# A change to a kernel

A Trainium2 kernel in raw Bass. Each change is traced through the code before it is run; then its result is given, and at the end why.

## The inputs

The reference program's inputs, by name, type and shape:

~~~text
L0_attn_hidden_states: float32 [8, 512, 256]
L0_attn_Wq: float32 [256, 256]
L0_attn_Wk: float32 [256, 256]
L0_attn_Wv: float32 [256, 256]
L0_attn_Wb: float32 [4, 256]
L0_attn_conv_q: float32 [256, 4]
L0_attn_conv_k: float32 [256, 4]
L0_attn_conv_v: float32 [256, 4]
L0_attn_fir_s: float32 [4, 64, 3]
L0_attn_fir_m: float32 [4, 64, 15]
L0_attn_fir_l: float32 [4, 64, 63]
L0_attn_gate_w: float32 [4, 5, 256]
L0_attn_gate_b: float32 [4, 5]
L0_attn_log_temp: float32 [4, 1]
L0_attn_eps_param: float32 [4, 1]
L0_attn_norm_w: float32 [64]
L0_attn_Wo: float32 [256, 256]
L0_ffn_weight: float32 [256, 256]
L0_ffn_aux_weight1: float32 [256, 256]
L0_ffn_aux_weight2: float32 [256, 256]
L0_ffn_bias: float32 [256]
L1_attn_Wq: float32 [256, 1024]
L1_attn_bq: float32 [1024]
L1_attn_Wkv: float32 [256, 256]
L1_attn_bkv: float32 [256]
L1_attn_Wo: float32 [1024, 256]
L1_ffn_Wr: float32 [48, 256]
L1_ffn_W1: float32 [48, 4, 256, 256]
L1_ffn_b1: float32 [48, 4, 256]
L1_ffn_W2: float32 [48, 4, 256, 64]
L1_ffn_b2: float32 [48, 4, 64]
L2_attn_Wq: float32 [256, 256]
L2_attn_Wk: float32 [256, 256]
L2_attn_Wv: float32 [256, 256]
L2_attn_Wo: float32 [256, 256]
L2_attn_q_scale: float32 [16]
L2_attn_k_scale: float32 [16]
L2_ffn_w_gate: int32 [768, 256]
L2_ffn_w_up: int32 [768, 256]
L2_ffn_w_down: int32 [256, 768]
L3_attn_W_in: float32 [1024, 256]
L3_attn_W_conv: float32 [512, 1, 4]
L3_attn_b_conv: float32 [512]
L3_attn_W_xproj: float32 [48, 512]
L3_attn_W_dt: float32 [512, 16]
L3_attn_b_dt: float32 [512]
L3_attn_A_log: float32 [512, 16]
L3_attn_D: float32 [512]
L3_attn_W_out: float32 [256, 512]
L3_ffn_w_router: float32 [256, 8]
L3_ffn_w1: float32 [8, 256, 512]
L3_ffn_w3: float32 [8, 256, 512]
L3_ffn_w2: float32 [8, 512, 256]
L3_ffn_ws1: float32 [256, 512]
L3_ffn_ws3: float32 [256, 512]
L3_ffn_ws2: float32 [512, 256]
~~~

## The kernel

This version passes the check below. Parts that the changes do not touch are left out, as marked.

~~~python
from contextlib import ExitStack
import math
import numpy as np
import concourse.bass as bass
from concourse import mybir
P = 128
NB = 8
L = 512
D = 256
NT = L // P
KD = D // P
EPS = 1e-5
# ... lines 13 to 21 left out
class Scope:
# ... lines 23 to 29 left out
    def sb(self, name, shape, dt=F32):
        return self.ctx.enter_context(self.nc.sbuf_tensor(f"{self.stage}_{name}", shape, dt))
    def ps(self, name, shape, dt=F32):
        return self.ctx.enter_context(self.nc.psum_tensor(f"{self.stage}_{name}", shape, dt))
# ... lines 34 to 38 left out
        engines = (self.nc.sync, self.nc.scalar, self.nc.vector, self.nc.tensor, self.nc.gpsimd)
# ... lines 40 to 80 left out
        last = nc.vector.bn_stats(n.stat[:, t, :], n.x[:, t, :])
    link(last)
    for t in range(NT):
        last = nc.vector.bn_aggr(n.mv[:, t, :], n.stat[:, t, :])
# ... lines 85 to 94 left out
def norm_in_tensor(nc, pe, n, xT_ps, ident):
    for t in range(NT):
        pe.wait_ge(n.xn_ready, t + 1)
        for k in range(KD):
            last = nc.tensor.transpose(xT_ps[k][:, t * P:(t + 1) * P], n.xn[:, t, k * P:(k + 1) * P], ident[:, :])
# ... lines 100 to 106 left out
        last = nc.vector.bn_stats(n.ystat[:, t, :], y(t))
    link(last)
    for t in range(NT):
        last = nc.vector.bn_aggr(n.ymv[:, t, :], n.ystat[:, t, :])
# ... lines 111 to 152 left out
def first_norm(nc, sc, n, src, c, xT_ps, dch, y):
    with nc.Block() as block:
# ... lines 155 to 168 left out
        def _(pe):
            norm_in_tensor(nc, pe, n, xT_ps, c.ident)
# ... lines 171 to 176 left out
def constants(nc, ctx):
    c = Consts()
    c.seams = ExitStack()
    c.ident = ctx.enter_context(nc.sbuf_tensor("ident", [P, P], F32))
# ... lines 181 to 188 left out
    with nc.Block() as block:
        @block.gpsimd
        def _(pool):
            nc.gpsimd.memset(c.ident[:, :], 0.0)
# ... lines 193 to 199 left out
            for ident in (c.ident, c.ident16):
                nc.gpsimd.affine_select(out=ident[:, :], in_=ident[:, :], compare_op=ALU.not_equal, fill=1.0,
# ... lines 202 to 211 left out
def seam_buffers(nc, c):
# ... lines 213 to 218 left out
    (c.lead_in, c.lead_var, c.lead_spread, c.lead_done, c.carry_raw, c.carry_x_in, c.carry_var, c.carry_spread, c.carry_scaled,
     c.carry_whole, c.carry_kept) = (
        ctx.enter_context(nc.semaphore(s)) for s in (
# ... lines 222 to 233 left out
        last = nc.vector.bn_stats(c.lead_stat[:, t, :], c.lead[:, t, :])
    link(last)
    for t in range(NT):
        last = nc.vector.bn_aggr(c.lead_mv[:, t, :], c.lead_stat[:, t, :])
# ... lines 238 to 246 left out
        last = nc.vector.tensor_scalar(c.lead[:, t, :], c.lead[:, t, :], c.lead_mv[:, t, 0:1], c.lead_rstd[:, t:t + 1],
                                       ALU.subtract, ALU.mult)
# ... lines 249 to 254 left out
        last = nc.vector.bn_stats(c.carry_stat[:, t, :], c.carry[:, t, :])
    link(last)
    for t in range(NT):
        last = nc.vector.bn_aggr(c.carry_mv[:, t, :], c.carry_stat[:, t, :])
# ... lines 259 to 268 left out
        last = nc.vector.tensor_scalar(c.carry[:, t, :], c.carry[:, t, :], c.carry_mv[:, t, 0:1], c.carry_rstd[:, t:t + 1],
                                       ALU.subtract, ALU.mult)
# ... lines 271 to 281 left out
        last = nc.vector.bn_stats(n.stat[:, t, :], n.x[:, t, :])
    link(last)
    for t in range(NT):
        last = nc.vector.bn_aggr(n.mv[:, t, :], n.stat[:, t, :])
# ... lines 286 to 299 left out
def stage_tanh_mlp(nc, w, src, dst, c):
# ... lines 301 to 304 left out
    with Scope(nc, "mlp") as sc:
# ... lines 306 to 330 left out
        with nc.Block() as block:
# ... lines 332 to 453 left out
            def _(pe):
                def turn(b):
# ... lines 456 to 458 left out
                    for k in range(KD):
                        for t in range(NT):
                            last = nc.tensor.transpose(pX[k][:, t * P:(t + 1) * P], xn[:, t, k * P:(k + 1) * P], c.ident[:, :])
# ... lines 462 to 522 left out
def stage_int_swiglu(nc, w, src, dst, c):
# ... lines 524 to 529 left out
    before = c.seam
    seam = c.open_seam(rows_of(src)[NB - 1], rows_of(dst)[NB - 1], 2)
    PIECES = 3
    with Scope(nc, "isw") as sc:
# ... lines 534 to 568 left out
        with nc.Block() as block:
# ... lines 570 to 712 left out
            def _(pe):
                def turn(b):
# ... lines 715 to 720 left out
                    for k in range(KD):
                        for t in range(NT):
                            last = nc.tensor.transpose(pX[k][:, t * P:(t + 1) * P], rows_in[:, t, k * P:(k + 1) * P], c.ident[:, :])
# ... lines 724 to 794 left out
def stage_moe_top2(nc, w, src, dst, c):
# ... lines 796 to 809 left out
    before = c.seam
    with Scope(nc, "top2") as sc:
# ... lines 812 to 845 left out
        bank = [sc.ps(f"bank{k}", [P, L]) for k in range(8)]
# ... lines 847 to 875 left out
        with nc.Block() as block:
# ... lines 877 to 1101 left out
            def _(pe):
# ... lines 1103 to 1118 left out
                for b in range(NB):
# ... lines 1120 to 1128 left out
                    for t in range(NT):
                        for k in range(KD):
                            last = nc.tensor.transpose(bank[2 * (b % 2) + k][:, t * P:(t + 1) * P],
                                                       rows_of_batch[:, t, k * P:(k + 1) * P], c.ident[:, :])
# ... lines 1133 to 1166 left out
                def turn_x(j):
# ... lines 1168 to 1172 left out
                    for k in range(KD):
                        last = nc.tensor.transpose(bank[5][:, k * P:(k + 1) * P], xg[:, j % XRING, k * P:(k + 1) * P],
                                                   c.ident[:, :])
                    last.then_inc(z["xg_ps"], 1)
                def turn_h(j):
# ... lines 1178 to 1180 left out
                    for m in range(JH):
                        last = nc.tensor.transpose(bank[4][:, m * P:(m + 1) * P], g[:, j % 2, m * P:(m + 1) * P],
                                                   c.ident[:, :])
# ... lines 1184 to 1294 left out
def stage_mqa(nc, w, src, dst, c):
# ... lines 1296 to 1308 left out
    before = c.seam
    seam = c.open_seam(rows_of(src)[NB - 1], rows_of(dst)[NB - 1], NT)
    with Scope(nc, "mqa") as sc:
# ... lines 1312 to 1360 left out
        with nc.Block() as block:
# ... lines 1362 to 1546 left out
            def _(pe):
                def turn_x(b, k):
# ... lines 1549 to 1556 left out
                    for t in range(NT):
                        last = nc.tensor.transpose(pX[:, t * P:(t + 1) * P], rows_in[:, t, k * P:(k + 1) * P], c.ident[:, :])
# ... lines 1559 to 1588 left out
                def turn(n):
# ... lines 1590 to 1592 left out
                    for k in range(units[n][2] + 1):
                        last = nc.tensor.transpose(pT[n % 2][:, k * P:(k + 1) * P], prob[:, n % 4, k * P:(k + 1) * P], c.ident[:, :])
# ... lines 1595 to 1684 left out
def stage_silu_mha(nc, w, src, dst, c):
# ... lines 1686 to 1698 left out
    S = NG * NU
# ... lines 1700 to 1705 left out
    before, sums_of = c.unfinished
# ... lines 1707 to 1745 left out
    with Scope(nc, "mha") as sc:
# ... lines 1747 to 1823 left out
        with nc.Block() as block:
# ... lines 1825 to 1951 left out
            def _(dve):
# ... lines 1953 to 2050 left out
                def place_selectors():
                    dve.wait_ge(zeroed, 4)
                    for t in range(QT):
                        last = nc.vector.tensor_reduce(ssel[:, t, t:Q:QT], c.ident[:, :].rearrange("p (d h) -> p h d", d=DH),
# ... lines 2055 to 2226 left out
            def _(pe):
# ... lines 2228 to 2240 left out
                def turn_rows(b, k):
# ... lines 2242 to 2244 left out
                    for t in range(NT):
                        last = nc.tensor.transpose(out[:, t * P:(t + 1) * P], xn[:, t, k * P:(k + 1) * P], c.ident[:, :])
# ... lines 2247 to 2450 left out
def stage_mamba(nc, w, src, dst, c):
# ... lines 2452 to 2466 left out
    before = c.seam
    seam = c.open_seam(rows(src)[NB - 1], rows(dst)[NB - 1], 2)
    next_rows = dst.rearrange("b (p t) d -> b p t d", t=NT)
    with Scope(nc, "mamba") as sc:
# ... lines 2471 to 2562 left out
        with nc.Block() as block:
# ... lines 2564 to 2935 left out
            def _(pe):
# ... lines 2937 to 2940 left out
                def turn(b, k):
# ... lines 2942 to 2947 left out
                    for t in range(NT):
                        last = nc.tensor.transpose(out[:, tok(t)], rows_in[:, t, k * P:(k + 1) * P], c.ident[:, :])
# ... lines 2950 to 2987 left out
                def turn_b(b):
                    out = into(use("bc", b))
                    consumed(pe, use("xp", b))
                    for t in range(NT):
                        last = nc.tensor.transpose(out[:, t * NS:(t + 1) * NS], xdbl[0:NS, tok(t)], c.ident[0:NS, 0:NS])
                    last.then_inc(z["x_ps"], 1)
                def turn_e(b, t):
                    out = into(use("et", b, t))
                    pe.wait_ge(z["e_ready"], CT * (b + 1))
                    for ct in range(CT):
                        last = nc.tensor.transpose(out[:, ct * P:(ct + 1) * P], decay[:, ct, tok(t)], c.ident[:, :])
                    last.then_inc(z["x_ps"], 1)
                def back(o, ct):
                    out = into(use("back", o, ct))
                    pe.wait_ge(z["gated"], CT * o + ct + 1)
                    for t in range(NT):
                        last = nc.tensor.transpose(out[:, tok(t)], res[:, o % 2, t, ct * P:(ct + 1) * P], c.ident[:, :])
# ... lines 3005 to 3017 left out
                def input_of(n):
# ... lines 3019 to 3024 left out
                    for t in range(NT):
                        last = nc.tensor.transpose(pB[n % 2][:, tok(t)], dBT[:, r % RS, t, ct * P:(ct + 1) * P], c.ident[:, :])
                    last.then_inc(z["b_ps"], 1)
                def add_state(n):
# ... lines 3029 to 3032 left out
                    for t in range(NT):
                        last = nc.tensor.matmul(pY[ct][:, tok(t)], hC[:, n % RO, tok(t)], c.ident[:, :], is_transpose=True,
# ... lines 3035 to 3097 left out
            def _(pool):
# ... lines 3099 to 3149 left out
                for ct in range(CT):
                    nc.gpsimd.tensor_scalar(d_diag[:, ct, :], c.ident[:, :], d_skip[:, ct:ct + 1], None, ALU.mult)\
# ... lines 3152 to 3183 left out
def stage_expert_choice(nc, w, src, dst, c):
    E, S, _, M = w["L1_ffn_W1"].shape
# ... lines 3186 to 3201 left out
    before = c.seam
    with Scope(nc, "expert") as sc:
# ... lines 3204 to 3237 left out
        bank = [sc.ps(f"bank{k}", [P, L]) for k in range(4)]
# ... lines 3239 to 3250 left out
        with nc.Block() as block:
# ... lines 3252 to 3412 left out
            def _(pe):
                def turn_rows(b):
# ... lines 3415 to 3421 left out
                    for t in range(NT):
                        for k in range(KD):
                            last = nc.tensor.transpose(bank[2 * (b % 2) + k][:, t * P:(t + 1) * P],
                                                       rows_in[:, t, k * P:(k + 1) * P], c.ident[:, :])
# ... lines 3426 to 3444 left out
                for a in range(2):
                    for k in range(MT):
                        at = (a * MT + k) * ES
                        last = nc.tensor.transpose(bank[3][:, at:at + ES], b1r[:, a, k::MT], c.ident[0:ES, 0:ES])
                last.then_inc(z["b1_ps"], 1)
                pe.wait_ge(z["drawn"], 1)
                for g, part in enumerate((first, second)):
                    nc.tensor.transpose(bank[g][:, 0:E], vals[part, :], c.ident[part, part])
                    last = nc.tensor.transpose(bank[g][:, E:2 * E], idx_f[part, :], c.ident[part, part])
# ... lines 3454 to 3459 left out
                nc.tensor.transpose(bank[0][0:E, 0:CAP], vals_t[:, :], c.ident[:, :]).then_inc(z["top_ps"], 1)
                pe.wait_ge(z["wgt_done"], 1)
                nc.tensor.transpose(bank[1][:, 0:E], top[:, :], c.ident[0:E, 0:E]).then_inc(z["wgt_ps"], 1)
                pe.wait_ge(z["wgt_ready"], 1)
                def turn(e):
# ... lines 3465 to 3467 left out
                    for k in range(KD):
                        last = nc.tensor.transpose(bank[e % 2][:, k * P:(k + 1) * P], xg[:, e % GR, k::KD], c.ident[:, :])
# ... lines 3470 to 3548 left out
def stage_delta(nc, w, src, dst, c):
# ... lines 3550 to 3555 left out
    HF = NB // HB
    CH = P // HB
    NCH = L // CH
# ... lines 3559 to 3562 left out
    FG = D // C8
    FQ = FG // 4
# ... lines 3565 to 3575 left out
    with Scope(nc, "delta") as sc:
# ... lines 3577 to 3592 left out
        k_t = sc.sb("k_t", [P, KD, NCH, P])
        kr = sc.sb("kr", [P, NCH, D])
# ... lines 3595 to 3615 left out
        bank = [sc.ps(f"bank{k}", [P, L]) for k in range(8)]
# ... lines 3617 to 3632 left out
        S = [S_of[:, hf, :, :].rearrange("p b (k d) -> p b k d", k=KD) for hf in range(HF)]
# ... lines 3634 to 3644 left out
        kz = kr[:, :, :].rearrange("p (n b) d -> p n b d", b=HB)
# ... lines 3646 to 3658 left out
        NAMES = ("late_in", "small_in", "fir_in", "wq_in", "wk_in", "wv_in", "cleared", "setup", "bias", "f_ps", "f_sb", "h_ps", "h_sb", "h_st", "w_built", "xn_done",
                 "var_ready", "rstd_ready", "xT_ps", "xnT_ready", "proj_ps", "tap0", "conv_done", "c_ready", "sq_ready",
                 "gate_ps", "len_ps", "logit_ready", "beta_ready", "beta_st", "beta_in", "vr_ps", "vr_ready", "v_st",
                 "vn_in", "vg_ready", "gl_ps", "gl_ready", "soft_sub", "soft_exp", "soft_done", "root", "kr_ps",
                 "kr_ready", "g_ps", "g_ready", "lt_in", "lt_sum", "lt_root", "t_ready", "t_st", "pads", "vt_ps",
                 "vp_ready", "w_used", "prod_ready", "o_part", "o_st", "qk_ps", "qk_kept", "v_kept", "kr_kept", "kz_clear",
# ... lines 3665 to 3676 left out
        def chunk(t, k, ch, part=slice(0, P)):
            return t[part, k, ch, :]
        def k_of(s, part=slice(0, P)):
            ch, hf = divmod(s, HF)
            return [k_t[part, k, ch, :] if hf else early[part, ch % 3, D + k * P:D + (k + 1) * P] for k in range(KD)]
# ... lines 3682 to 3706 left out
        with nc.Block() as block:
            @block.sync
            def _(sp):
# ... lines 3710 to 3754 left out
                def keep(part):
                    to, of, first = ((0, q_t, 0), (0, q_t, 1), (D, k_t, 0), (D, k_t, 1))[part]
                    sp.dma_start(a_d.rearrange("n p x -> p n x")[:, :, to + first * P:to + (first + 1) * P], of[:, first, :, :])\
                        .then_inc(z["qk_kept"], 16)
                def keep_keys(hf, part):
                    some = slice(part * NCH // 2, (part + 1) * NCH // 2)
                    sp.dma_start(k_d[hf].rearrange("n p d -> p n d")[:, some, :], kr[:, some, :]).then_inc(z["kr_kept"], 16)
# ... lines 3762 to 3793 left out
                for hf in range(HF):
# ... lines 3795 to 3844 left out
                                     by_chunk[BETA:BETA + H, :, lanes(bb)]).then_inc(z["beta_st"], 16)
                    if hf == 0:
                        for g in range(FG - 4, FG):
                            store_table(g)
                    sp.wait_ge(z["beta_st"], 64 * (hf + 1))
                    sp.dma_start(bs[:, :, :], by_partition(b_d, hf)).then_inc(z["beta_in"], 16)
                    sp.wait_ge(z["c_ready"], PAIRS * (hf + 1))
                    sp.wait_ge(z["len_ps"], 2 * HB * (hf + 1))
                    sp.wait_ge(z["gate_ps"], HB * (hf + 1))
                    for g in range(FG):
                        n = FG * hf + g
                        if hf == 0:
                            sp.wait_ge(w_st[place[g]], 16 * (turn_of[g] + 1))
                        if n >= 3:
                            sp.wait_ge(z["w_used"], n - 2)
                        sp.dma_start(wr[:, n % 3, :], w_d[g]).then_inc(w_ld[n % 3], 16)
                        if hf == 0 and g % 8 == 4:
                            keep(g // 8)
                        if hf and g in (4, 8):
                            sp.wait_ge(z["kr_ready"], NCH // 2 * HF)
                            keep_keys(hf, g // 4 - 1)
                        if hf and g in (12, 14, 16):
                            load_early(g // 2 - 6)
                    if hf:
                        sp.wait_ge(z["kz_clear"], 1)
                        for s in range(4):
                            load_keys(s)
                    sp.wait_ge(z["t_ready"], hf + 1)
                    sp.dma_start(by_partition(t_d, hf), xt[:, :, :, :].rearrange("p q j i -> p q (j i)"))\
                        .then_inc(z["t_st"], 16)
                    if hf == 0:
                        load_x(HB)
                        load_x(HB + 1)
                    sp.wait_ge(z["t_st"], 16 * (hf + 1))
                    load_inverses(hf, 0)
                    load_inverses(hf, 1)
                    sp.wait_ge(z["o_part"], FQ * (hf + 1))
                    sp.dma_start(runs_of(o_d, hf), vn[:, :, :]).then_inc(z["o_st"], 16)
                    if hf == 0:
# ... lines 3884 to 3889 stand in the diff
                    load_rows(hf, 0)
                sp.wait_ge(z["o_st"], 16 * HF)
                for hf in range(HF):
                    load_filtered(hf, 0)
                for s in range(NS + 8):
                    ch, hf = divmod(s, HF)
                    for p in pair_at(s, 4):
                        store_tokens(p)
                        if p // HF % 2 and p // HF // 2 < NCH // 4 - 1:
                            load_rows(p % HF, p // HF // 2 + 1)
                    for p in pair_at(s, 1):
                        if p // HF % 2 and p // HF // 2 < NCH // 4 - 1:
                            load_filtered(p % HF, p // HF // 2 + 1)
                    if hf == 0 and ch + 3 < NCH:
                        load_early(ch + 3)
                    if s + 4 < HF * (NCH - 1):
                        load_keys(s + 4)
                for i in range(2):
                    sp.wait_ge(y_st[i], 64 * PAIR // 2)
            @block.vector
            def _(dve):
                link = Chain(dve, z["dch"]).link
                def stats(a):
                    dve.wait_ge(x_in[a % 2], 16 * (a // 2 + 1))
                    if a >= 2:
                        dve.wait_ge(z["xn_done"], a - 1)
                    for t in range(NT):
                        last = nc.vector.bn_stats(stat[:, a % 2, t, :], x[:, a % 2, t, :])
                    link(last)
                    for t in range(NT):
                        last = nc.vector.bn_aggr(mv[:, a % 2, t, :], stat[:, a % 2, t, :])
                    last.then_inc(z["var_ready"], 1)
                def scale(a):
                    dve.wait_ge(z["rstd_ready"], 2 * (a + 1))
                    if a >= 2:
                        dve.wait_ge(z["xT_ps"], a - 1)
                    if a == HB:
                        dve.wait_ge(z["t_st"], 16)
# ... lines 3928 to 3951 left out
                nc.vector.tensor_reduce(e8[:, :], c.ident[:, :].rearrange("p (r c) -> p c r", c=C8), AX.X, ALU.add)\
# ... lines 3953 to 3959 left out
                def reversed_taps():
                    dve.wait_ge(z["h_ps"], 1)
                    for k in range(KD):
                        for i, f in enumerate("sml"):
                            first = FIRST[f] + R - 1
                            last = nc.vector.tensor_copy(hp[:, k, first:first + TAPS[i]], h_at(k, i))
                    last.then_inc(z["h_sb"], 1)
                def biases():
                    dve.wait_ge(z["small_in"], 16 * SMALL)
                    dve.wait_ge(z["setup"], 1)
                    nc.vector.tensor_tensor(gbias[:, :], gbias[:, :], gtemp[:, :], ALU.mult).then_inc(z["bias"], 1)
                def late_scales():
                    dve.wait_ge(z["late_in"], 16 * LATE)
                    for k in range(KD):
                        nc.vector.tensor_scalar(wt["o"][:, k, :], wt["o"][:, k, :], norm_w[:, 0:1], None, ALU.mult)
                    link(nc.vector.tensor_scalar(geps[:, :], geps[:, :], 0.0, 0.2, ALU.max, ALU.min))
                    link(nc.vector.tensor_scalar(gscale[:, :], geps[:, :], -float(NG), 1.0, ALU.mult, ALU.add))
                for hf in range(HF):
                    base = HB * hf
                    rqk = rqk_of[:, hf, :, :, :]
                    stats(base)
                    if hf == 0:
                        taps()
                    scale(base)
                    if hf == 0:
                        reversed_taps()
                    for bb in range(HB):
                        a = base + bb
                        if bb + 1 < HB:
                            stats(a + 1)
                        if a == 0:
                            dve.wait_ge(z["small_in"], 16 * SMALL)
                        conv(3 * a)
                        if bb + 1 < HB:
                            scale(a + 1)
                        if a == 0:
                            biases()
                            late_scales()
                        conv(3 * a + 1)
# ... lines 3999 to 4011 stand in the diff
                        by_tile = ps[:, 0:8 * GX].rearrange("p (n x) -> p n x", x=GX)
                        if s >= 2:
                            nc.vector.tensor_scalar(rqk[:, 0, some, :], by_tile[:, :, SSQ:], 1e-6, None, ALU.add)
                            nc.vector.tensor_scalar(rqk[:, 1, some, :],
                                                    ps[:, 8 * GX:8 * (GX + H)].rearrange("p (n x) -> p n x", x=H),
                                                    1e-6, None, ALU.add)
                        nc.vector.tensor_copy(gate[:, s // 2, some, :, :],
                                              by_tile[:, :, 0:H * NG].rearrange("p n (h g) -> p n h g", h=H))\
                            .then_inc(z["gl_ready"], 1)
                    dve.wait_ge(z["g_st"], 64 * NCH // 4 * (hf + 1))
                    nc.vector.memset(vp[:, :, :, 0:PAD * HB], 0.0).then_inc(z["pads"], 1)
                    for q in range(SQ):
                        last = nc.vector.memset(flat_t(xt, q)[:, 0:CH * CH:CH + 1], 1.0)
                    link(last)
                    dve.wait_ge(z["root"], hf + 1)
                    link(nc.vector.reciprocal(rqk[:, :, :, :], rqk[:, :, :, :]))
                    flat = gate[:, :, :, :, :].rearrange("p a n h g -> p (a n h) g")
                    all_g = lambda t: t.unsqueeze(2).to_broadcast([P, 2 * NCH * H, NG])
                    per_h = lambda t: t.unsqueeze(1).unsqueeze(3).to_broadcast([P, 2 * NCH, H, NG])
                    of_h = gate[:, :, :, :, :].rearrange("p a n h g -> p (a n) h g")
                    link(nc.vector.tensor_reduce(gred[:, :], flat, AX.X, ALU.max))
                    nc.vector.tensor_tensor(flat, flat, all_g(gred[:, :]), ALU.subtract).then_inc(z["soft_sub"], 1)
                    dve.wait_ge(z["lt_in"], 16 * (hf + 1))
                    for q in range(SQ):
                        last = nc.vector.tensor_scalar(rs[:, q, :], flat_t(lt, q)[:, 0:CH * CH:CH + 1], 1e-6, None, ALU.add)
                    last.then_inc(z["lt_sum"], 1)
                    dve.wait_ge(z["lt_root"], hf + 1)
                    link(nc.vector.reciprocal(rs[:, :, :], rs[:, :, :]))
                    dve.wait_ge(z["beta_in"], 16 * (hf + 1))
                    nc.vector.scalar_tensor_tensor(ab[:, :, :], rs[:, :, :], -1.0, bs[:, :, :], ALU.mult, ALU.mult)
                    link(nc.vector.tensor_tensor(lt[:, :, :, :], lt[:, :, :, :],
                                                 rs[:, :, :].unsqueeze(3).to_broadcast([P, SQ, CH, CH]), ALU.mult))
                    link(nc.vector.tensor_tensor(lt[:, :, :, :], lt[:, :, :, :],
                                                 ab[:, :, :].unsqueeze(2).to_broadcast([P, SQ, CH, CH]), ALU.mult))
                    dve.wait_ge(z["soft_exp"], hf + 1)
                    link(nc.vector.tensor_reduce(gred[:, :], flat, AX.X, ALU.add))
                    link(nc.vector.reciprocal(gred[:, :], gred[:, :]))
                    link(nc.vector.tensor_tensor(flat, flat, all_g(gred[:, :]), ALU.mult))
                    link(nc.vector.tensor_tensor(of_h, of_h, per_h(gscale[:, :]), ALU.mult))
                    link(nc.vector.tensor_tensor(of_h, of_h, per_h(geps[:, :]), ALU.add))
                    nc.vector.tensor_tensor(rqk[:, 0, :, :], rqk[:, 0, :, :], gate[:, 1, :, :, 3], ALU.mult)\
                        .then_inc(z["soft_done"], 1)
                    def products(q):
                        n = FQ * hf + q
                        dve.wait_ge(z["w_used"], 4 * (n + 1))
                        if n >= 2:
                            dve.wait_ge(z["o_part"], n - 1)
                        for i, f in enumerate("lms"):
                            shape = dict(g=4, s=R)
                            weights = gate[:, 0, :, q // 2, i_of[f]].unsqueeze(1).unsqueeze(3).to_broadcast([P, 4, R, C8])
                            nc.vector.tensor_tensor(
                                prod[:, n % 2, i, :].rearrange("p (g s c) -> p g s c", **shape),
                                bank[3 * (n % 2) + i][:, :].rearrange("p (g s c) -> p g s c", **shape), weights, ALU.mult)\
                                .then_inc(z["prod_ready"], 1)
                    i_of = {"s": 0, "m": 1, "l": 2}
                    def substitute(j):
                        below, left = CH - 1 - j, j + 1
                        part = tmp[:, :, 0:left * below].rearrange("p q (c i) -> p q c i", i=below)
                        link(nc.vector.tensor_tensor(part, xt[:, :, 0:left, j:j + 1].to_broadcast([P, SQ, left, below]),
                                                     lt[:, :, j:j + 1, j + 1:].to_broadcast([P, SQ, left, below]), ALU.mult))
                        link(nc.vector.tensor_tensor(xt[:, :, 0:left, j + 1:], xt[:, :, 0:left, j + 1:], part, ALU.add))
                    j = 0
                    for q in range(FQ):
                        while j < min(CH - 1, 4 * (q + 1) + 3):
                            substitute(j)
                            j += 1
                        products(q)
# ... lines 4079 to 4084 stand in the diff
                    if hf == 0:
                        dve.wait_ge(early_in[ch % 3], 16 * (ch // 3 + 1))
                    dve.wait_ge(z["kq_ps"], s - 1)
                    link(nc.vector.tensor_tensor(by_head(res[:, s % 2, :]), by_head(bank[0][:, 0:D]),
                                                 rqk_of[:, hf, 1, ch, :].unsqueeze(2).to_broadcast([P, H, DH]), ALU.mult))
                    nc.vector.tensor_tensor(res[:, s % 2, :], v_of(s), res[:, s % 2, :], ALU.subtract).then_inc(z["res_ready"], 1)
                def adjusted(s):
                    dve.wait_ge(z["ua_ps"], s + 1)
                    if s >= 2:
                        dve.wait_ge(z["out_ps"], s - 1)
                    ch, hf = divmod(s, HF)
                    nc.vector.tensor_tensor(by_head(ua[:, s % 2, :]), by_head(bank[5][:, 0:D]),
                                            rqk_of[:, hf, 1, ch, :].unsqueeze(2).to_broadcast([P, H, DH]), ALU.mult)\
                        .then_inc(z["ua_ready"], 1)
                def gated(s):
                    ch, hf = divmod(s, HF)
                    p = HF * (ch // 2) + hf
                    dve.wait_ge(z["out_ps"], s + 1)
                    if p >= 4 and ch % 2 == 0:
                        dve.wait_ge(z["oT_ps"], p - 3)
                    nc.vector.tensor_tensor(by_head(og[:, p % 4, ch % 2, :]), by_head(bank[3 + hf][:, 0:D]),
                                            rqk_of[:, hf, 0, ch, :].unsqueeze(2).to_broadcast([P, H, DH]), ALU.mult)\
                        .then_inc(z["og_ready"], 1)
                def state(s):
                    hf = s % HF
                    dve.wait_ge(z["ks_ps"], s + 1)
                    dve.wait_ge(z["s_zero"], 1)
                    nc.vector.tensor_copy(S[hf][0:DH, :, :, 0:DH].rearrange("p b k d -> p (b k) d"),
                                          bank[7 if hf else 1][0:DH, :].rearrange("p (b d) -> p b d", d=DH))\
                        .then_inc(z["s_dve"], 1)
                def squares(p):
                    dve.wait_ge(z["og_sq"], p + 1)
                    nc.vector.tensor_reduce(ss[:, :], sqo[:, :, :].rearrange("p n (h d) -> p (n h) d", d=DH), AX.X, ALU.add)\
                        .then_inc(z["og_ss"], 1)
                def normalise(p):
                    dve.wait_ge(z["og_rs"], 2 * (p + 1))
                    of = og[:, p % 4, :, :].rearrange("p n (h d) -> p (n h) d", d=DH)
                    nc.vector.tensor_tensor(of, of, ss[:, :].unsqueeze(2).to_broadcast([P, 2 * H, DH]), ALU.mult)\
# ... lines 4123 to 4129 left out
                    link(last)
                    for t in range(2):
                        last = nc.vector.bn_aggr(ymv[:, t, :], ystat[:, t, :])
                    last.then_inc(z["y_var"], 1)
                for s in range(NS + 8):
                    if s == 1:
                        dve.wait_ge(z["o_part"], FQ * HF)
                    if HF <= s < NS:
                        residue(s)
                    for p in pair_at(s, 2):
                        normalise(p)
                    if s < NS:
                        adjusted(s)
                    if 1 <= s <= NS:
                        gated(s - 1)
                    for p in pair_at(s, 1):
                        squares(p)
                    for p in pair_at(s, 3):
                        out_stats(p)
                    if s < HF * (NCH - 1):
                        state(s)
            @block.scalar
            def _(act):
                def turned(a):
                    act.wait_ge(z["xT_ps"], a + 1)
                    if a >= 2:
                        act.wait_ge(z["gate_ps"], a - 1)
                    for k in range(KD):
                        last = nc.scalar.activation(xnT[:, a % 2, k, :], bank[k][:, :], ACT.Copy)
                    last.then_inc(z["xnT_ready"], 1)
                def tap0(n):
                    if n >= 2:
                        act.wait_ge(z["c_ready"], n - 1)
                    for m in range(KD):
                        act.wait_ge(z["proj_ps"], KD * n + m + 1)
                        nc.scalar.activation(acc[:, n % 2, m, :], bank[2 + 2 * (n % 2) + m][:, :], ACT.Copy,
                                             scale=wconv["qkv"[n % 3]][:, m, CONV - 1:CONV]).then_inc(z["tap0"], 1)
                def silu(n):
# ... lines 4168 to 4173 stand in the diff
                    nc.scalar.activation(out, acc[:, n % 2, :, :].rearrange("p k (n i) -> p k n i", i=CH), ACT.Silu).then_inc(z["c_ready"], 1)
                    if s < 2:
                        act.wait_ge(z["c_ready"], n + 1)
                        if a:
                            act.wait_ge(z["len_ps"], 2 * a + s - 1)
                        nc.scalar.activation(sq2[:, s, :, :].rearrange("p k (n i) -> p k n i", i=CH), out, ACT.Square).then_inc(z["sq_ready"], 1)
                def logits(a):
                    act.wait_ge(z["gate_ps"], a + 1)
                    act.wait_ge(z["len_ps"], 2 * (a + 1))
                    if a == 0:
                        act.wait_ge(z["bias"], 1)
                        act.wait_ge(z["setup"], 1)
                    nc.scalar.activation(logit[:, :, a % HB, :], bank[6][:, :].rearrange("p (n i) -> p n i", i=R),
                                         ACT.Identity, bias=gbias[:, 0:1], scale=gtemp[:, 0:1])
                    nc.scalar.activation(by_chunk[:, :, lanes(a % HB)], bank[6][:, :].rearrange("p (n i) -> p n i", i=CH),
                                         ACT.Identity, bias=gbias[:, 0:1], scale=gtemp[:, 0:1])\
                        .then_inc(z["logit_ready"], 1)
                for hf in range(HF):
                    base = HB * hf
                    rqk = rqk_of[:, hf, :, :, :]
                    turned(base)
                    if hf == 0:
                        act.wait_ge(z["small_in"], 16 * SMALL)
                        nc.scalar.activation(gtemp[:, :], gtemp[:, :], ACT.Exp, scale=-1.0).then_inc(z["setup"], 1)
                    for bb in range(HB):
                        for s in range(3):
                            n = 3 * (base + bb) + s
                            tap0(n)
                            if bb or s:
                                silu(n - 1)
                            if s == 1 and bb:
                                logits(base + bb - 1)
                            if s == 2 and bb + 1 < HB:
                                turned(base + bb + 1)
                    silu(3 * base + PAIRS - 1)
                    logits(base + HB - 1)
                    def gram_copies(i):
                        n = NCH // 4 * hf + i
# ... lines 4212 to 4236 left out
                    def regroup(q):
                        n = FQ * hf + q
# ... lines 4239 to 4245 left out
                    def filter_in(q):
                        n = FQ * hf + q
# ... lines 4248 to 4251 left out
                        nc.scalar.activation(vp[:, n % 2, :, PAD * HB:],
                                             bank[6 + n % 2][:, :].rearrange("p (g x) -> p g x", g=4), ACT.Copy)\
                            .then_inc(z["vp_ready"], 1)
# ... lines 4255 to 4260 left out
                    for q in range(2, FQ):
                        filter_in(q)
                        if q + 2 < FQ:
# ... lines 4264 to 4311 left out
            def _(pe):
                def turn(a):
# ... lines 4314 to 4316 left out
                    for t in range(NT):
                        for k in range(KD):
                            last = nc.tensor.transpose(bank[k][:, t * P:(t + 1) * P], xn[:, a % 2, t, k * P:(k + 1) * P],
                                                       c.ident[:, :])
# ... lines 4321 to 4349 left out
                for k in range(KD):
                    for i, f in enumerate("sml"):
                        last = nc.tensor.transpose(f_at(k, i)[0:TAPS[i], :], fir[f][:, k, :], c.ident[:, :])
# ... lines 4353 to 4361 left out
                for hf in range(HF):
# ... lines 4363 to 4369 left out
                        a = base + bb
                        project(3 * a)
                        if bb:
                            lengths(a - 1)
                        project(3 * a + 1)
                        project(3 * a + 2)
                        if bb + 1 < HB:
                            turn(a + 1)
                        gates(a)
                    lengths(base + HB - 1)
                    pe.wait_ge(z["c_ready"], 3 * base + PAIRS - 1)
                    pe.wait_ge(z["conv_done"], 3 * base + PAIRS - 1)
                    pe.wait_ge(z["xnT_ready"], base + HB)
                    def gram(i):
                        n = NCH // 4 * hf + i
                        if i >= 2:
                            pe.wait_ge(z["g_ready"], 2 * (n - 1))
                        for odd in range(2):
                            for t in range(4):
                                for h in range(odd, H, 2):
                                    k = chunk(k_t, h // 2, 4 * i + t, half(h))
                                    at_col = (2 * t + h // 2) * CH
                                    for bb in range(HB):
                                        last = nc.tensor.matmul(bank[2 - 2 * (n % 2) + odd][lanes(bb), at_col:at_col + CH],
                                                                k[:, lanes(bb)], k[:, lanes(bb)], start=True, stop=True)
                            last.then_inc(z["g_ps"], 1)
                    gram(0)
                    pe.wait_ge(z["c_ready"], 3 * base + PAIRS)
                    pe.wait_ge(z["conv_done"], 3 * base + PAIRS)
                    for i in range(NCH // 2):
                        n = NCH // 2 * hf + i
                        if i >= 2:
                            pe.wait_ge(z["vr_ready"], n - 1)
                        for t in range(2):
                            for k in range(KD):
                                last = nc.tensor.transpose(bank[4 + n % 2][:, t * D + k * P:t * D + (k + 1) * P],
                                                           chunk(v_t, k, 2 * i + t), c.ident[:, :])
                        last.then_inc(z["vr_ps"], 1)
# ... lines 4408 to 4422 stand in the diff
                            pe.wait_ge(z["gl_ready"], 4 * hf + s - 1)
                        for i in range(8):
                            t = 8 * (s % 2) + i
                            if s < 2:
                                last = nc.tensor.transpose(bank[2 + s % 2][:, i * GX:(i + 1) * GX],
                                                           logit[0:GX, :, :, t].rearrange("p n b -> p (n b)"),
                                                           c.ident[0:GX, 0:GX])
                            else:
                                nc.tensor.transpose(bank[2 + s % 2][:, i * GX:(i + 1) * GX], by_chunk[0:GX, t, :],
                                                    c.ident[0:GX, 0:GX])
# ... lines 4433 to 4439 stand in the diff
                    pe.wait_ge(z["vn_in"], 16 * (hf + 1))
                    def filter_turn(q):
                        n = FQ * hf + q
                        pe.wait_ge(z["vg_ready"], n + 1)
                        if q >= 2:
                            pe.wait_ge(z["vp_ready"], n - 1)
                        for i in range(4):
                            last = nc.tensor.transpose(bank[6 + n % 2][:, i * P:(i + 1) * P],
                                                       vg[:, n % 2, i, :, :].rearrange("p s c -> p (s c)"), c.ident[:, :])
                        last.then_inc(z["vt_ps"], 1)
                    def filters(q):
                        n = FQ * hf + q
                        pe.wait_ge(z["vp_ready"], n + 1)
                        if q >= 2:
                            pe.wait_ge(z["prod_ready"], 3 * (n - 1))
                        for i in range(4):
                            g = FG * hf + 4 * q + i
                            pe.wait_ge(w_ld[g % 3], 16 * (g // 3 + 1))
                            for f in "lms":
                                out = bank[3 * (n % 2) + "lms".index(f)][:, i * P:(i + 1) * P]
                                for d in range(BLOCKS[f]):
                                    at_col = WCOL[f] + d * P
                                    last = nc.tensor.matmul(out, vp[:, n % 2, i, HB * (PAD - d):HB * (PAD - d) + P],
                                                            wr[:, g % 3, at_col:at_col + P], start=(d == 0),
                                                            stop=(d == BLOCKS[f] - 1), skip_group_check=True)
                            last.then_inc(z["w_used"], 1)
                    filter_turn(0)
                    for q in range(FQ):
# ... lines 4468 to 4473 stand in the diff
                    if odd:
                        pe.wait_ge(z["qk_ps"], 2 * s + 1)
                    elif s:
                        pe.wait_ge(z["attn_raw"], s)
                    if hf == 0 and not odd:
                        pe.wait_ge(early_in[ch % 3], 16 * (ch // 3 + 1))
                    for h in range(odd, H, 2):
                        for bb in range(HB):
                            last = nc.tensor.matmul(bank[2][lanes(bb), h * CH:(h + 1) * CH], k_of(s, half(h))[h // 2][:, lanes(bb)],
                                                    q_of(s, half(h))[h // 2][:, lanes(bb)], start=True, stop=True)
                    last.then_inc(z["qk_ps"], 1)
                def state_times(s):
                    ch, hf = divmod(s, HF)
                    pe.wait_ge(z["s_dve"], s - 1)
                    pe.wait_ge(z["s_act"], s - 1)
                    for k in range(KD):
                        for bb in range(HB):
                            last = nc.tensor.matmul(bank[0][lanes(bb), k * P:(k + 1) * P], k_of(s)[k][:, lanes(bb)],
                                                    S[hf][:, bb, k, :], start=True, stop=True)
                    last.then_inc(z["kq_ps"], 1)
                    pe.wait_ge(z["og_ready"], s - 1)
                    for k in range(KD):
                        for bb in range(HB):
                            nc.tensor.matmul(bank[3 + hf][lanes(bb), k * P:(k + 1) * P], q_of(s)[k][:, lanes(bb)],
                                             S[hf][:, bb, k, :], start=(k == 0), stop=False, skip_group_check=True)
                def inverse_times(s):
                    ch, hf = divmod(s, HF)
                    if ch in (0, 4):
                        pe.wait_ge(te_in[hf][ch // 4], 64)
                    turned = min((s - 1 - 6) // 2 + 1, PAIR)
                    if turned > 0:
                        pe.wait_ge(z["oT_ready"], turned)
                    if ch:
                        pe.wait_ge(z["res_ready"], s - 1)
                    rest = res[:, s % 2, :] if ch else v_of(s)
                    for h in range(H):
                        for bb in range(HB):
                            last = nc.tensor.matmul(bank[5][lanes(bb), cols(h)], te[lanes(bb), hf, H * ch + h, :],
# ... lines 4512 to 4532 left out
                def out_turn(p):
                    pe.wait_ge(z["og_norm"], p + 1)
                    for k in range(KD):
                        for t in range(2):
                            last = nc.tensor.transpose(bank[5][:, (2 * k + t) * P:(2 * k + t + 1) * P],
                                                       og[:, p % 4, t, k * P:(k + 1) * P], c.ident[:, :])
# ... lines 4539 to 4571 left out
            def _(pool):
# ... lines 4573 to 4598 left out
                for hf in range(HF):
# ... lines 4600 to 4612 left out
                    for q in range(FQ):
                        n = FQ * hf + q
# ... lines 4615 to 4627 left out
                        if hf and q == 3:
                            pool.wait_ge(z["kr_kept"], 32 * HF)
# ... lines 4630 to 4691 left out
def chunk_masks(chunk):
# ... lines 4693 to 4696 left out
    while s < chunk:
        m.append(lower(s))
        s *= 2
    m.append(((i // chunk == j // chunk) & (i <= j)).astype(np.float32))
# ... lines 4701 to 4734 left out
~~~

## The check

Each version is built for the chip and then run in the instruction-level simulator with its race detector on. The run must end, and the outputs must be finite and agree with the reference within bounds. A version can fail by a data race, a semaphore race, a deadlock, NaN or inf, wrong values, a read of memory that it has not written, or a refusal by the build. The simulator fills memory that was never written with NaN and refuses most reads of bytes that still belong to an earlier tile. The race detector takes semaphore waits and drains, with what follows from them, as order. Queue order serves between TensorE's matmuls and transposes, except in the row-tile case below; on another engine it does not order a compute instruction's write after an earlier compute instruction's read, whatever the distance. It also counts as data races, when nothing orders them, two engines on one PSUM bank and 32-partition quadrant, reads included; two matmuls from different row tiles of one tiling mode into one bank and quadrant; and two Pool instructions in which different Q7 cores both read or both write the same 16 partitions, the cores being counted from each operand's start partition. A wait on an engine's compute instruction covers its earlier compute instructions. Most reads of SBUF or PSUM bytes last written under another tensor's name are refused, padding included.

## Change 1, to the kernel above

~~~diff
--- before.py
+++ after.py
@@ -3884,6 +3884,7 @@
                         for part in range(2):
                             some = slice(part * NCH // 2, (part + 1) * NCH // 2)
                             sp.dma_start(a_d.rearrange("n p x -> p n x")[:, some, 2 * D:], vr[:, some, :]).then_inc(z["v_kept"], 16)
+                        sp.wait_ge(z["kr_ready"], NCH // 2)
                         for part in range(2):
                             keep_keys(hf, part)
                 for hf in range(HF):
@@ -3999,13 +4000,16 @@
                         conv(3 * a + 2)
                     dve.wait_ge(z["vr_ps"], NCH // 2 * (hf + 1))
                     nc.vector.memset(xt[:, :, :, :], 0.0)
-                    for i in range(NCH // 2):
-                        n = NCH // 2 * hf + i
-                        dve.wait_ge(z["kr_ps"], n + 1)
-                        if n == NCH // 2:
-                            dve.wait_ge(z["kr_kept"], 32)
-                        nc.vector.tensor_copy(kr[:, 2 * i:2 * i + 2, :].rearrange("p n d -> p (n d)"), bank[6 + n % 2][:, :])\
-                            .then_inc(z["kr_ready"], 1)
+                    def key_rows():
+                        for i in range(NCH // 2):
+                            n = NCH // 2 * hf + i
+                            dve.wait_ge(z["kr_ps"], n + 1)
+                            if n == NCH // 2:
+                                dve.wait_ge(z["kr_kept"], 32)
+                            nc.vector.tensor_copy(kr[:, 2 * i:2 * i + 2, :].rearrange("p n d -> p (n d)"), bank[6 + n % 2][:, :])\
+                                .then_inc(z["kr_ready"], 1)
+                    if hf:
+                        key_rows()
                     for s in range(4):
                         dve.wait_ge(z["gl_ps"], 4 * hf + s + 1)
                         ps, some = bank[2 + s % 2], slice(8 * (s % 2), 8 * (s % 2) + 8)
@@ -4079,6 +4083,8 @@
                     nc.vector.tensor_tensor(xt[:, :, :, :], xt[:, :, :, :],
                                             bs[:, :, :].unsqueeze(3).to_broadcast([P, SQ, CH, CH]), ALU.mult)\
                         .then_inc(z["t_ready"], 1)
+                    if hf == 0:
+                        key_rows()
                 by_head = lambda a: a.rearrange("p (h d) -> p h d", d=DH)
                 def residue(s):
                     ch, hf = divmod(s, HF)
@@ -4168,6 +4174,7 @@
                     a, s = n // 3, n % 3
                     if n == PAIRS:
                         act.wait_ge(z["qk_kept"], 64)
+                        act.wait_ge(z["kr_ps"], NCH // 2)
                         act.wait_ge(z["o_part"], FQ)
                     act.wait_ge(z["conv_done"], n + 1)
                     out = (q_t, k_t, v_t)[s][:, :, :, lanes(a % HB)]
@@ -4408,15 +4415,18 @@
                     for i in range(1, NCH // 4):
                         gram(i)
                     pe.wait_ge(z["logit_ready"], base + HB)
-                    for i in range(NCH // 2):
-                        n = NCH // 2 * hf + i
-                        if i >= 2:
-                            pe.wait_ge(z["kr_ready"], n - 1)
-                        for t in range(2):
-                            for k in range(KD):
-                                last = nc.tensor.transpose(bank[6 + n % 2][:, t * D + k * P:t * D + (k + 1) * P],
-                                                           chunk(k_t, k, 2 * i + t), c.ident[:, :])
-                        last.then_inc(z["kr_ps"], 1)
+                    def turn_keys():
+                        for i in range(NCH // 2):
+                            n = NCH // 2 * hf + i
+                            if i >= 2:
+                                pe.wait_ge(z["kr_ready"], n - 1)
+                            for t in range(2):
+                                for k in range(KD):
+                                    last = nc.tensor.transpose(bank[6 + n % 2][:, t * D + k * P:t * D + (k + 1) * P],
+                                                               chunk(k_t, k, 2 * i + t), c.ident[:, :])
+                            last.then_inc(z["kr_ps"], 1)
+                    if hf:
+                        turn_keys()
                     pe.wait_ge(z["g_ready"], NCH // 2 * (hf + 1))
                     for s in range(4):
                         if s >= 2:
@@ -4433,7 +4443,8 @@
                                 last = nc.tensor.transpose(bank[2 + s % 2][:, 8 * GX + i * H:8 * GX + (i + 1) * H],
                                                            by_chunk[SSK:SSK + H, t, :], c.ident[SSK:SSK + H, SSK:SSK + H])
                         last.then_inc(z["gl_ps"], 1)
-                    pe.wait_ge(z["kr_ready"], NCH // 2 * (hf + 1))
+                    if hf:
+                        pe.wait_ge(z["kr_ready"], NCH // 2 * HF)
                     pe.wait_ge(z["vr_ready"], NCH // 2 * (hf + 1))
                     pe.wait_ge(z["g_ready"], NCH // 2 * (hf + 1))
                     pe.wait_ge(z["gl_ready"], 4 * (hf + 1))
@@ -4468,6 +4479,9 @@
                         if q + 1 < FQ:
                             filter_turn(q + 1)
                         filters(q)
+                    if hf == 0:
+                        pe.wait_ge(z["vp_ready"], FQ)
+                        turn_keys()
                     pe.wait_ge(z["prod_ready"], 3 * FQ * (hf + 1))
                 def scores(s, odd):
                     ch, hf = divmod(s, HF)
~~~

### Trace

1. The diff, hunk by hunk.
- SP, end of hf 0: adds `sp.wait_ge(z["kr_ready"], NCH // 2)` before `keep_keys`, which reads kr.
- DVE: the PSUM to kr copies (banks 6/7, kr_ps, kr_kept, kr_ready) become `key_rows()`, called at the old place only when hf is nonzero.
- DVE, after `t_ready`: `key_rows()` for hf 0.
- ACT, `silu` at n == PAIRS: adds a wait for kr_ps 8.
- PE: the k_t transposes become `turn_keys()`, at the old place only for hf 1.
- PE: the kr_ready wait before `filter_turn` is kept only for hf 1.
- PE, after the hf 0 filters: waits for vp_ready FQ, then calls `turn_keys()`.

2. Numbers. The definitions of HB and C8 are left out. `FG = D // C8`, the groups of 4 and the `lanes(bb)` use fit HB = 4, CH = 32, NCH = 16, HF = 2, PAIRS = 12, C8 = 8, FG = 32, FQ = 8. NCH // 2 = 8, so each half makes 8 key trips, two chunks each, filling 2*D = 512 fp32 columns, which is one bank. No shape has changed, and c.ident and k_t keep their operand roles. Both helpers use the current `hf` and are called in the iteration that defines them, so n = 0..7 for hf 0 and 8..15 for hf 1.

3. Do the moved transposes meet a reader of banks 6/7? In hf 0, `filter_turn(q)` writes `bank[6 + n % 2]` for n = 0..7. ACT's `filter_in` reads the bank and increments vp_ready once per n. After filters(7), PE waits for vp_ready 8, and FQ is 8. That covers ACT's reads of both banks. `filters` and `products` use banks 0 to 5 only, so DVE may still be in products(7) without touching the new target.

4. The key ring in hf 0. Trips 0 (bank 6) and 1 (bank 7) carry no kr_ready wait, and step 3 freed both banks. Trip 2 waits for kr_ready 1, so DVE copy 0 has left bank 6. Trip 4 waits for 3, freeing bank 6 from copy 2. Trip 7 waits for kr_ready 6, so copy 5 has left bank 7. DVE copy n waits for kr_ps n+1. Counts match up to 8.

5. Do DVE and PE wait on each other for ever? Before its hf 0 `key_rows`, DVE needs w_used 32 for products(7), which filters(7) on PE supplies ahead of `turn_keys`. t_ready is DVE's own increment. PE in `turn_keys` needs vp_ready 8 from ACT and kr_ready from DVE. ACT's filter_in(7) needs the transposes of filter_turn(7), issued earlier. After the keys PE waits for prod_ready 24, produced before DVE enters `key_rows`. No cycle among these printed lines. The ACT lines at 4212 to 4260 are partly left out, so any key semaphore used there cannot be read.

6. SP. In hf 0, SP stores t, loads two x batches, loads inverses, waits for o_part 8, stores o and v, then waits for kr_ready 8. DVE reaches copy 7 without needing a later SP transfer: lt_in and beta_in are consumed before t_ready, and w_ld loads were issued in the g loop. Once 8 is met, all of kr for hf 0 has landed, and both halves read by `keep_keys(0, part)` are covered. The wait is necessary, because t_ready now precedes the copies, and it is present.

7. Reuse of kr in hf 1. The trip with n = 8 waits for kr_kept 32, both hf 0 stores. The hf 1 stores cannot add to that count early, since SP first waits for kr_ready 16. Pool's kr work begins after kr_kept 64. In hf 0 the old copies kept kr live from their early place to the final store, so moving the write later leaves only a gap in which no printed line uses kr.

8. k_t is now read later. Who may overwrite it? The hf 1 key activation is silu(13), and the q one is silu(12). silu(12) waits for kr_ps 8 and comes first on ACT. An increment on the last transpose of trip 7 covers the earlier PE transposes, so every hf 0 read of k_t ends first. The old `qk_kept` 64 wait still covers the DMA reads. PE can reach kr_ps 8 without anything ACT does after silu(12): its ACT need is vp_ready from hf 0.

9. What followed from the removed wait on the DVE side? `memset(xt)` and the later diagonal memset to 1.0 overlap, on one engine. Previously copies 0 and up made a round trip through PE. In hf 0 that is gone. Another round trip remains: gl_ready from trip s = 0 follows the memset, PE at s = 2 waits for gl_ready 1, and DVE waits for gl_ps 3 before the diagonal write. The memset is therefore complete.

10. The removed hf 0 wait before filter_turn(0). No key copy is in flight then. Bank 6 was read by `logits`, covered by `logit_ready` base+HB. DVE's earlier PSUM reads are covered by gl_ready 4. The remaining waits for vr_ready, g_ready and gl_ready clear banks 0 to 5.

11. Does anything protect copies 6 and 7 at the end of hf 0? PE leaves `turn_keys` knowing only kr_ready 6, and its next wait is prod_ready 24, which DVE signalled earlier. In hf 1 `gates(4)` writes bank 6 (read back in `logits`), so a DVE read could be caught mid-way.
The chain: `project(12)` consumes xnT of batch 4. ACT's turned(4) waits for xT_ps 5, and turn(4) transposes xn of batch 4. That xn comes from DVE `scale(4)`, which follows `key_rows` on DVE. The waits inside project and turn are in left-out lines, but they are untouched and consume that same data. A wait on scale(4) covers copies 6 and 7, so gates and the lengths matmuls, whichever bank they take, come after. turn(4) itself writes banks 0/1, cleared by prod_ready 24.

12. hf 1. `turn_keys` and `key_rows` stand at their old places. Trips 8 and 9 have no kr_ready wait, but step 11's order and conv_done 24 put them after copies 6 and 7. Trip 10 waits for kr_ready 9. The PE wait for 16 before filter_turn remains. Semaphores kr_ps and kr_ready run monotonically to 16 with one incrementing engine each, so no wait can be met by a different increment.

13. Weighing. Banks 6/7, k_t, kr and the semaphore cycles all close on printed waits. The riskiest new access is the DVE read of banks 6 and 7 by copies 6 and 7, with no direct kr_ready wait on PE afterwards. It is closed by `scale(a)` following `key_rows()` on DVE and by `act.wait_ge(z["xT_ps"], a + 1)` ahead of the hf 1 projections. What remains is an unseen ACT or Pool line that might use the old key timing. The forecast is that the version passes.

Verdict before the run: it passes the check (chance of passing: 84 in 100).

### Result

The version passed the check. It also gave the right result on a Trainium2 chip.

## Why change 1 passed

A near version failed with a data race:

~~~text
RaceCondition: Single-core race (core 0)
READ(delta_kr) without proper synchronization with prior op WRITE(delta_kr) which is DVE instruction #262, but this READ is only synchronized with DVE instructions through #261. The current op is SDMA packets on HWDGE queue of SP (qSPDynamicHW) engines 0,1,2,3,4,5,6,7,8,9,10,11,12,13,14,15 (#210 on engine 0).
Prior Instruction I-1350 : DVE TensorCopy wait:S[delta_kr_ps]>=1 out=[dt.float32@delta_kr_set:[[4096, 128], [1, 512]]] in=[dt.float32@delta_bank6_set:[[512, 128], [1, 512]]]  update:S[delta_kr_ready]++1
[cut]
~~~

From that version to this one:

~~~diff
--- before.py
+++ after.py
@@ -3885,4 +3885,5 @@
                             some = slice(part * NCH // 2, (part + 1) * NCH // 2)
                             sp.dma_start(a_d.rearrange("n p x -> p n x")[:, some, 2 * D:], vr[:, some, :]).then_inc(z["v_kept"], 16)
+                        sp.wait_ge(z["kr_ready"], NCH // 2)
                         for part in range(2):
                             keep_keys(hf, part)
~~~

Moving the hf 0 key copies behind `t_ready` takes away what used to cover the kr store. SP's `sp.wait_ge(z["t_ready"], hf + 1)` formerly followed every `key_rows` copy in DVE order. Now it covers only the work before them, and `o_part` needs nothing from them either. The added `sp.wait_ge(z["kr_ready"], NCH // 2)` waits for 8, the increment of the last hf 0 copy, so both `keep_keys(hf, part)` stores read finished rows.

The near version lacks exactly that line. Its message names the TensorCopy with `wait:S[delta_kr_ps]>=1`, which is copy 0, as #262, and says the queue's read is synchronized only through #261. That is likely the `xt` multiply that increments `t_ready`, the instruction just ahead of `key_rows()`. The reader on SP's queue is likely the first `keep_keys(0, ...)` store. The deciding rule comes from the check and the message: a read must be ordered after its writer by semaphore waits or drains, or by what follows from them. The Trainium skill's DMA page agrees that waits happen on the issuing sequencer before dispatch.

Two other added waits state orders that other lines also give. `pe.wait_ge(z["vp_ready"], FQ)` asks for the count of 8 that `filters(7)` has already waited for with `pe.wait_ge(z["vp_ready"], n + 1)`, and that count frees banks 6 and 7. `act.wait_ge(z["kr_ps"], NCH // 2)` names the order of the k_t reads before the hf 1 SiLU writes; `tap0(12)`, ahead of `silu(12)` on ACT, already waits for `proj_ps` counts that likely come from `project(12)`, which PE issues after `turn_keys()`. Dropping either was not run.

The trace in hindsight. The forecast was right. Step 6 decided it: it says the SP wait is necessary because `t_ready` now precedes the copies, and the near version's race confirms this. The recount gives 8 key trips per half, `vp_ready` 8, `w_used` 32, `prod_ready` 24, `kr_kept` 32 and `qk_kept` 64; NCH = 16 also agrees with the 4096 row step in the message. One sentence goes too far: step 13 says that banks 6/7 close on printed waits, while step 11 itself says that the waits inside `project` and `turn` are in left-out lines. Step 13 names the bank 6/7 reads by copies 6 and 7 as riskiest, while the shown near failure was at the store of kr. Step 11 rested on left-out lines in `project`, `turn` and `gates`, step 3 partly on the unseen first `filter_in` calls, and step 2 on inferred HB and C8. The pass settles the doubts about unseen ACT and Pool lines for this check.

To carry over. When an engine's copies are moved behind the semaphore increment that a DMA queue waits on, check that each DMA reading the copied buffer now waits for the increment of the last copy that it reads, or of a later compute instruction of that engine, or is otherwise ordered after that copy by waits or drains and what follows from them. Check likewise that the old readers of the reused PSUM banks and the next writer of the copies' source are ordered by counts that reach the moved work.
